# A change to a kernel

A Trainium2 kernel in raw Bass. Each change is traced through the code before it is run; then its result is given, and at the end why.

## The kernel

This version passes the check below. Parts that the changes do not touch are left out, as marked.

~~~python
from contextlib import ExitStack
import numpy as np
import concourse.bass as bass
from concourse import mybir
ALU = mybir.AluOpType
ACT = mybir.ActivationFunctionType
AX = mybir.AxisListType
F32, F16, BF16, I32 = mybir.dt.float32, mybir.dt.float16, mybir.dt.bfloat16, mybir.dt.int32
P = 128
NB, S, D = 32, 128, 256
NH, DH = 4, 64
NE, HID = 8, 1024
G = 4
NG = NB // G
NT = NB * S
CK = D // P
MK = HID // P
R = G * NH
GC = 3 * NH
ROW = D + 4
REGION = NT + P
RING = 3
TILES = 2 * NT // P + NE - 1
OUT = 2 * RING
SPARE = NE * REGION
PIECES = 2
WSCALE = 16.0
W1, W2 = CK * HID, MK * D
EPS = 1e-5
NEG = -1e30
SPLIT = {e - 1: (e,) for e in range(NE)}
C_IDENT = 0
C_TRI = C_IDENT + P
C_W8 = C_TRI + P
C_EBASE = C_W8 + NE
C_THR = C_EBASE + NE
C_TILE = C_THR + NB
C_TOK = C_TILE + TILES
C_LA = C_TOK + NB
C_LB = C_LA + 1
C_MM = C_LB + 1
C_RA = C_MM + 1
C_RB = C_RA + 1
C_F32 = C_RB + NH
B_IDENT = 0
B_MASK = B_IDENT + P
B_TRI = B_MASK + NH * P
B_ONES = B_TRI + P
B_BASE = B_ONES + P
C_BF = B_BASE + NE
def after(eng, sem, value):
    if isinstance(value, int) and value <= 0:
        return
    eng.wait_ge(sem, value)
def apart(eng, sem):
    eng.sem_inc(sem, 1)
def build(nc, x, ctx_n, ctx_t, gate_w_in, gate_b_in, gamma, rw_t, w1, w2, cf, cb, pad_rows, out):
    with ExitStack() as stack:
        def sb(name, shape, dt=F32):
            return stack.enter_context(nc.sbuf_tensor(name, shape, dt))
        def ps(name, shape, dt=F32):
            return stack.enter_context(nc.psum_tensor(name, shape, dt))
        def sem(name):
            return stack.enter_context(nc.semaphore(name))
        rows = nc.dram_tensor("rows", (SPARE + P, ROW), F32, kind="Internal").ap()
        wsplit = nc.dram_tensor("wsplit", (NE, P, 2 * (W1 + W2)), F16, kind="Internal").ap()
        cst = sb("cst", [P, C_F32])
        cbf = sb("cbf", [P, C_BF], BF16)
        ident = cst[:, C_IDENT:C_IDENT + P]
        tri = cst[:, C_TRI:C_TRI + P]
        tri_h = cbf[:, B_TRI:B_TRI + P].bitcast(F16)
        ones_h = cbf[:, B_ONES:B_ONES + P].bitcast(F16)
        base_h = cbf[:, B_BASE:B_BASE + NE].bitcast(F16)
        pad = sb("pad", [P, ROW])
        gate_w = sb("gate_w", [P, 3 * CK, GC])
        gate_b = sb("gate_b", [P, G, GC])
        gam = sb("gam", [P, D])
        rwT = sb("rwT", [P, CK, NE])
        mhalf = sb("mhalf", [P, R])
        xa = sb("xa", [P, NB, D])
        kT = [sb(f"kT{p}", [P, G, CK, P]) for p in range(3)]
        ctn = [sb(f"ctn{p}", [P, G, D]) for p in range(2)]
        vt = [sb(f"vt{p}", [P, G, NH, DH + 1]) for p in range(2)]
        st1 = sb("st1", [P, G, 6])
        mv1 = sb("mv1", [P, G, 2])
        ve1 = sb("ve1", [P, G])
        rs1 = sb("rs1", [P, G])
        nm1 = sb("nm1", [P, G])
        xn = sb("xn", [P, G, D])
        qT = [sb(f"qT{p}", [P, G, CK, P]) for p in range(2)]
        gsb = sb("gsb", [P, G, GC])
        ga = sb("ga", [P, G, NH])
        ge = sb("ge", [P, G, NH])
        gl_ = sb("gl_", [P, G, NH])
        lf = sb("lf", [P, G, NH])
        csb = sb("csb", [P, G, NH])
        at = sb("at", [P, G, 32])
        ms = sb("ms", [P, P])
        lA = sb("lA", [P, P])
        rM = sb("rM", [P, NH, P])
        mm_ = sb("mm", [P, G, NH])
        en = [sb(f"en{p}", [P, R]) for p in range(2)]
        dt_ = [sb(f"dt{i}", [P, 2, 512]) for i in range(2)]
# ... lines 104 to 117 left out
        rT = sb("rT", [P, G, CK, P])
        rowb = [sb(f"rowb{p}", [P, G, ROW]) for p in range(2)]
        lg = sb("lg", [P, G, NE])
        lg2 = sb("lg2", [P, G, NE])
        eq = sb("eq", [P, G, NE])
        key = sb("key", [P, G, NE])
        m1 = sb("m1", [P, G])
        m2 = sb("m2", [P, G])
        km1 = sb("km1", [P, G])
        km2 = sb("km2", [P, G])
        oh = sb("oh", [P, 2, G, NE])
        msk = [sb(f"msk{p}", [P, G + 1, NE], F16) for p in range(2)]
        sa = sb("sa", [P, 2, G, NE])
        d21 = sb("d21", [P, G])
        e21 = sb("e21", [P, G])
        den = sb("den", [P, G])
        c1 = sb("c1", [P, G])
        slot = [sb(f"slot{p}", [P, 2, G], I32) for p in range(2)]
        wring = sb("wring", [P, RING, 2 * (W1 + W2)], F16)
        wst = [wring[:, p, :].bitcast(F32) for p in range(2)]
        wcv1 = sb("wcv1", [P, 2 * (W1 + W2)], F16)
        wcv = [wring[:, 2, :], wcv1[:, :]]
        te3 = hn[:, :, :].rearrange("p r d -> p (r d)")[:, 0:NE * NB].rearrange("p (e j) -> p e j", e=NE)
        te = sb("te", [P, NE])
        ncnt = sb("ncnt", [P, NE])
        ctl = sb("ctl", [P, NE])
        wt = sb("wt", [P, NE])
        le, lw = (t[:, :, :].rearrange("p a n -> p (a n)")[:, 0:TILES * NE].rearrange("p (i e) -> p i e", e=NE)
                  for t in (dt_[0], ct[0]))
        idr = sb("idr", [P, TILES])
        etab = sb("etab", [P, TILES])
        ekey = sb("ekey", [P, TILES])
        adr = sb("adr", [P, TILES])
        ad2 = sb("ad2", [P, TILES])
        chg = sb("chg", [P, TILES])
        tab = sb("tab", [P, 3, TILES], I32)
        padr = sb("padr", [P, NE], I32)
        xrow = [sb(f"xrow{i}", [P, ROW]) for i in range(RING)]
        free = dt_[0][:, :, :].rearrange("p a n -> p (a n)")
        xT = [free[:, D * i:D * (i + 1)].bitcast(F16).rearrange("p (j n) -> p j n", j=2 * CK) for i in range(RING)]
        gf = [dt_[1][:, a, :] for a in range(2)]
        gh, gl = ([ct[0][:, i, :].bitcast(F16)[:, 4 * P * a:4 * P * (a + 1)].rearrange("p (m n) -> p m n", m=4)
                   for a in range(2)] for i in range(2))
        cw0 = sb("cwd", [P, 1])
        cw = [sb(f"cw{i}", [P, 1]) for i in range(OUT)]
        yc = free[:, D * RING:D * (RING + 1)]
        yo = ([ct[1][:, :, :].rearrange("p a n -> p (a n)")[:, D * i:D * (i + 1)] for i in range(4)]
              + [vt[0][:, :, :, :].rearrange("p b h d -> p (b h d)")[:, D * i:D * (i + 1)] for i in range(OUT - 4)])
        dst = [sb(f"dst{i}", [P, 1], I32) for i in range(OUT)]
        bank = [ps(f"bank{i}", [P, 512]) for i in range(8)]
        T0, T1, K0, K1, D0, D1, UB, SB = bank
        TB, KB, DB = [T0, T1], [K0, K1], [D0, D1]
        VB = [UB, UB, K0, K1]
        SF = SB[:, 0:G * GC]
        CS = SB[:, 64:64 + R]
        LG = SB[:, 96:96 + G * NE]
        RK = SB[:, 128:128 + G * NE]
# ... lines 175 to 179 left out
        s_prepg = sem("prepared_by_pool")
        s_x = [sem(f"x_loaded{g}") for g in range(NG)]
        s_k = [sem(f"keys_loaded{p}") for p in range(3)]
        s_c = [sem(f"ctx_loaded{p}") for p in range(2)]
# ... lines 184 to 221 left out
        s_x1 = sem("x1_ready")
        s_x1o = sem("x1_stored")
        s_bn2 = sem("x1_stats")
        s_mv2 = sem("x1_mean_var")
# ... lines 226 to 236 left out
        s_e21 = sem("router_exp")
        s_rank = sem("ranks_ready")
        s_sa = sem("slots_picked")
        s_slot = sem("slots_ready")
        s_me = sem("meta_steps")
        s_meta = sem("row_meta")
        s_sc = [sem(f"rows_scattered{p}") for p in range(2)]
        s_wh1 = sem("first_weights_high")
        s_wh2 = sem("second_weights_high")
        s_wl1 = sem("first_weights_low")
        s_wl2 = sem("second_weights_low")
        s_wo = [sem(f"weights_stored{p}") for p in range(2)]
        s_cnt = sem("counts_ready")
        s_tb = sem("table_steps")
        s_pr = sem("pad_rows_known")
        s_tab = sem("table_ready")
        s_pad = sem("pads_stored")
        s_xr = [sem(f"tile_loaded{i}") for i in range(RING)]
        s_wr1 = [sem(f"tile_first_weights{i}") for i in range(RING)]
        s_wr2 = [sem(f"tile_second_weights{i}") for i in range(RING)]
        s_xtp = sem("tile_transposed")
        s_xth = sem("tile_T_high")
        s_xtc = sem("tile_T_low")
        s_h = sem("hidden_ready")
        s_gf = sem("gelu_full")
        s_gh = sem("gelu_high")
        s_glo = sem("gelu_low")
        s_m2 = sem("out_half_done")
        s_cw0 = sem("row_weight_step")
        s_cw = sem("row_weight")
        s_yc = sem("out_cross_copied")
        s_yo = sem("out_ready")
        s_oa = sem("out_added")
        s_apart = {n: sem(f"waits_apart_{n}") for n in ("sp", "pe", "dve", "pool")}
        N_CST = 16 * 4
        NR = 10
        NM = 4
        def groups(step):
            def group(g):
                return g if 0 <= g < NG else None
            for t in range(-2, NG + 2):
                step(t, *(group(t + i) for i in (2, 1, 0, -1, -2)))
        def tiles(eng, tile):
            def spot(j, it):
                return OUT * it + j, j % RING, j, OUT // RING * it + j // RING
            for j in range(OUT):
                tile(*spot(j, 0))
            with eng.Fori(1, TILES // OUT) as it:
                for j in range(OUT):
                    tile(*spot(j, it))
            for j in range(TILES % OUT):
                tile(*spot(j, TILES // OUT))
        block = stack.enter_context(nc.Block())
        @block.sync
        def _(sp):
            def load_x(g):
                sp.dma_start(xa[:, G * g:G * (g + 1), :], x[:, G * g:G * (g + 1), :]).then_inc(s_x[g], 16)
            def load_k(g):
                after(sp, s_kq, 2 * (g - 2))
                sp.dma_start(kT[g % 3][:, :, :, :], ctx_t[:, G * g:G * (g + 1)]).then_inc(s_k[g % 3], 16)
            def load_c(g):
                after(sp, s_vc, g - 1)
                sp.dma_start(ctn[g % 2][:, :, :], ctx_n[:, G * g:G * (g + 1)]).then_inc(s_c[g % 2], 16)
            def load_w(e):
                after(sp, s_wl1, e - 1)
                after(sp, s_wl2, e - 1)
                p = e % 2
                sp.dma_start(wst[p][:, 0:W1].rearrange("p (c n) -> p c n", c=CK),
                             w1[e].rearrange("(c p) n -> p c n", p=P)).then_inc(s_wst[p], 16)
                sp.dma_start(wst[p][:, W1:W1 + W2].rearrange("p (m n) -> p m n", m=MK),
                             w2[e].rearrange("(m p) n -> p m n", p=P)).then_inc(s_wst[p], 16)
            def store_w(e):
                sp.wait_ge(s_wl1, e + 1)
                sp.wait_ge(s_wl2, e + 1)
                sp.dma_start(wsplit[e], wcv[e % 2]).then_inc(s_wo[e % 2], 16)
            def store_x1(g):
                sp.wait_ge(s_x1, g + 1)
                sp.dma_start(out[g * G * P:(g + 1) * G * P, :].rearrange("(b p) d -> p b d", p=P),
                             xa[:, G * g:G * (g + 1), :]).then_inc(s_x1o, 16)
            load_x(0)
            sp.dma_start(cst[:, :], cf).then_inc(s_cst, 16)
# ... lines 318 to 331 left out
            def step(T, k, n, t, m, l):
                if k is not None and k > 1:
                    load_k(k)
                    load_c(k)
                    if k + 1 < NG:
                        load_x(k + 1)
                for e in SPLIT.get(T - 1, ()):
                    store_w(e)
                    if e + 2 < NE:
                        load_w(e + 2)
                if l is not None:
                    store_x1(l)
            groups(step)
            def load_rows(i, k, it):
                after(sp, s_xtp, i - RING + 1)
                after(sp, s_cw, i - RING + 1)
                r = sp.value_load(tab[0:1, 1, bass.ds(i, 1)], min_val=0, max_val=SPARE)
                sp.dma_start(xrow[k][:, :], rows[bass.ds(r, P), :]).then_inc(s_xr[k], 16)
            def load_weights(i, k, it):
                e = sp.value_load(tab[0:1, 0, bass.ds(i, 1)], min_val=0, max_val=NE - 1)
                need = sp.value_load(tab[0:1, 2, bass.ds(i, 1)], min_val=0, max_val=1)
                w_e = wsplit[bass.ds(e, 1)].rearrange("o p n -> (o p) n")
                for half, s_free, s_loaded in ((0, s_h, s_wr1), (1, s_m2, s_wr2)):
                    after(sp, s_free, 2 * (i - RING + 1))
                    for part in range(PIECES):
                        n = 2 * W1 // PIECES
                        at = slice((half * PIECES + part) * n, (half * PIECES + part + 1) * n)
                        sp.dma_start(wring[:, k, at], w_e[:, at], cond=need).then_inc(s_loaded[k], 16)
            def tile(i, k, o, it):
                load_rows(i, k, it)
                if not (isinstance(i, int) and i < RING):
                    load_weights(i, k, it)
            sp.wait_ge(s_tab, 1)
            for p in range(2):
                sp.wait_ge(s_wo[p], 16 * NE // 2)
            for i in range(RING):
                load_weights(i, i, 0)
            for p in range(2):
                sp.wait_ge(s_sc[p], 16 * (2 * G * NG // 2 + 1))
            sp.wait_ge(s_pad, 16 * NE)
            tiles(sp, tile)
            sp.wait_ge(s_oa, 16 * TILES)
        @block.tensor
        def _(pe):
            pe.wait_ge(s_cst, N_CST)
            pe.wait_ge(s_gws, 1)
            def turn(g, h):
                if h == 0:
                    pe.wait_ge(s_xn, g + 1)
                    after(pe, s_scan, g)
                    after(pe, s_lA, g)
                else:
                    after(pe, s_mm, g)
                after(pe, s_rTc, 2 * (g - 3) + h + 1)
                for b2 in range(2):
                    for j in range(CK):
                        mm = pe.transpose(TB[h][:, (2 * b2 + j) * P:(2 * b2 + j + 1) * P],
                                          xn[:, 2 * h + b2, j * P:(j + 1) * P], ident)
                mm.then_inc(s_tq, 1)
            def gates(g):
                pe.wait_ge(s_k[g % 3], 16 * (g // 3 + 1))
                after(pe, s_lgc, g - 2)
                for b in range(G):
                    pe.wait_ge(s_qk, 2 * g + b // 2 + 1)
                    for j in range(2 * CK):
                        left = qT[g % 2][:, b, j, :] if j < CK else kT[g % 3][:, b, j - CK, :]
                        mm = pe.matmul(SF[:, b * GC:(b + 1) * GC], left, gate_w[:, j, :],
                                       start=(j == 0), stop=(j == 2 * CK - 1))
                mm.then_inc(s_gt, 1)
            def cumsum(g):
                pe.wait_ge(s_lf, g + 1)
                pe.matmul(CS, tri, lf[:, :, :], start=True, stop=True).then_inc(s_csp, 1)
            def decay_turn(g):
                pe.wait_ge(s_ax, g + 1)
                pe.transpose(T0[:, 0:P], at[:, :, :].rearrange("p b j -> p (b j)"), ident).then_inc(s_lt, 1)
            def max_turn(g):
                pe.wait_ge(s_scan, g + 1)
                pe.transpose(T1[:, 0:P], ms[:, :], ident).then_inc(s_mt, 1)
            def logd(g, h):
# ... lines 411 to 414 left out
                for b2 in range(2):
                    pe.matmul(DB[b2][:, :], cbf[:, B_IDENT:B_IDENT + P], cbf[:, B_MASK:B_MASK + NH * P],
                              start=True, stop=False)
                for b2 in range(2):
                    r0 = 32 * (2 * h + b2)
                    pe.matmul(DB[b2][:, :], lA[r0:r0 + 32, :], rM[r0:r0 + 32, :, :],
                              start=False, stop=True).then_inc(s_d, 1)
            def scores(g, h):
                if h == 0:
# ... lines 424 to 427 left out
                for b2 in range(2):
                    b = 2 * h + b2
                    for hp in range(2):
                        for par in range(2):
                            rows_ = slice(DH * par, DH * par + DH)
                            o = KB[par][:, (2 * b2 + hp) * P:(2 * b2 + hp + 1) * P]
                            mm = pe.matmul(o, kT[g % 3][rows_, b, hp, :], qT[g % 2][rows_, b, hp, :],
                                           start=True, stop=True)
                mm.then_inc(s_kq, 1)
            def values(g, b):
                pe.wait_ge(s_ct, 4 * g + 2 * (b // 2) + 2)
# ... lines 439 to 445 left out
                for h4 in range(NH):
                    c0 = (2 * (b % 2) + h4 // 2) * P
                    mm = pe.matmul(VB[b][:, h4 * (DH + 1):(h4 + 1) * (DH + 1)],
                                   ct[b // 2][:, h4 % 2, c0:c0 + P], vt[g % 2][:, b, h4, :],
                                   start=True, stop=True)
                mm.then_inc(s_pv, 1)
            def router_turn(g, h):
                pe.wait_ge(s_xn2, 2 * g + h + 1)
                if h == 0:
                    pe.wait_ge(s_scan, min(g + 3, NG))
                    pe.wait_ge(s_lA, min(g + 3, NG))
                else:
                    pe.wait_ge(s_mm, min(g + 3, NG))
                after(pe, s_rTc, 2 * (g - 1) + h + 1)
                for b2 in range(2):
                    for j in range(CK):
                        mm = pe.transpose(TB[h][:, (2 * b2 + j) * P:(2 * b2 + j + 1) * P],
                                          rowb[g % 2][:, 2 * h + b2, j * P:(j + 1) * P], ident)
                mm.then_inc(s_rt, 1)
            def logits(g):
                after(pe, s_sa, g)
                pe.wait_ge(s_csb, min(g + 3, NG))
                for b in range(G):
                    pe.wait_ge(s_rTc, 2 * g + b // 2 + 1)
                    for j in range(CK):
                        mm = pe.matmul(LG[:, b * NE:(b + 1) * NE], rT[:, b, j, :], rwT[:, j, :],
                                       start=(j == 0), stop=(j == CK - 1))
                mm.then_inc(s_lg, 1)
            def ranks(g):
                pe.wait_ge(s_msk, g + 1)
                after(pe, s_csb, min(g + 4, NG))
                q = msk[g % 2]
                pe.matmul(RK, tri_h, q[:, 1:G + 1, :], start=True, stop=False, skip_group_check=True)
                for n in range(G):
                    mm = pe.matmul(RK[:, n * NE:], ones_h, q[:, 0:G - n, :], start=False,
                                   stop=(n == G - 1), skip_group_check=True)
                mm.then_inc(s_rank, 1)
            def step(T, k, n, t, m, l):
                if t is not None:
                    if t == 0:
                        pe.wait_ge(s_cbf, 16)
                    logd(t, 0)
                if n is not None:
                    turn(n, 0)
                if l is not None:
                    logits(l)
                if t is not None:
                    scores(t, 0)
                if n is not None:
                    turn(n, 1)
                if t is not None:
                    logd(t, 1)
                if n is not None:
                    gates(n)
                if t is not None:
                    scores(t, 1)
                    values(t, 0)
                if n is not None:
                    cumsum(n)
                if t is not None:
                    values(t, 1)
                if n is not None:
                    decay_turn(n)
                if l is not None:
                    ranks(l)
                if t is not None:
                    values(t, 2)
                if n is not None:
                    max_turn(n)
                if t is not None:
                    values(t, 3)
                if m is not None:
                    router_turn(m, 0)
                    router_turn(m, 1)
            groups(step)
            pe.wait_ge(s_cum, NG)
            pe.matmul(T0[:, 0:NE], ones_h, msk[NG % 2][:, 0, :], start=True, stop=True).then_inc(s_cnt, 1)
            XP, YP, HPS = SB, [K0, K1, UB], [D0, D1]
            xp = XP[:, 0:CK * P]
            def turn(i, k, it):
                pe.wait_ge(s_xr[k], 16 * (it + 1))
                after(pe, s_xtc, i)
                for j in range(CK):
                    mm = pe.transpose(xp[:, j * P:(j + 1) * P], xrow[k][:, j * P:(j + 1) * P], ident)
                mm.then_inc(s_xtp, 1)
            def hidden(i, k, it, a):
                if a == 0:
                    pe.wait_ge(s_wr1[k], 16 * PIECES * (it + 1))
                    pe.wait_ge(s_xtc, i + 1)
                after(pe, s_gf, 2 * i + a - 1)
                after(pe, s_gh, 2 * i + a - 1)
                for m4 in range(4):
                    m = 4 * a + m4
                    o = HPS[a][:, m4 * P:(m4 + 1) * P]
                    for c in range(CK):
                        hi = wring[:, k, c * HID + m * P:c * HID + (m + 1) * P]
                        lo = wring[:, k, W1 + c * HID + m * P:W1 + c * HID + (m + 1) * P]
                        pe.matmul(o, hi, xT[k][:, c, :], start=(c == 0), stop=False)
                        pe.matmul(o, hi, xT[k][:, CK + c, :], start=False, stop=False)
                        mm = pe.matmul(o, lo, xT[k][:, c, :], start=False, stop=(c == CK - 1))
                mm.then_inc(s_h, 1)
            def output(i, k, it, a):
                if a == 0:
                    pe.wait_ge(s_wr2[k], 16 * PIECES * (it + 1))
                pe.wait_ge(s_gh, 2 * i + a + 1)
                pe.wait_ge(s_glo, 2 * i + a + 1)
                if a == 0:
                    after(pe, s_yo, i - RING + 1)
                for m4 in range(4):
                    w = 2 * W1 + (4 * a + m4) * 2 * D
                    pe.matmul(YP[k][:, 0:2 * D], gh[a][:, m4, :], wring[:, k, w:w + 2 * D],
                              start=(a == 0 and m4 == 0), stop=False, skip_group_check=True)
                    mm = pe.matmul(YP[k][:, D:2 * D], gl[a][:, m4, :], wring[:, k, w:w + D],
                                   start=False, stop=(a == 1 and m4 == 3), skip_group_check=True)
                mm.then_inc(s_m2, 1)
            def tile(i, k, o, it):
                hidden(i, k, it, 0)
                if not (isinstance(i, int) and i == 0):
                    output(i - 1, (k - 1) % RING, it, 1)
                hidden(i, k, it, 1)
                if not (isinstance(i, int) and i == TILES - 1):
                    turn(i + 1, (k + 1) % RING, it + (k + 1) // RING)
                output(i, k, it, 0)
            pe.wait_ge(s_sa, NG)
            turn(0, 0, 0)
            tiles(pe, tile)
            output(TILES - 1, (TILES - 1) % RING, 0, 1)
        @block.scalar
        def _(act):
            act.preload_act_table_set("natural_log_exp_and_others")
            act.wait_ge(s_cst, N_CST)
            def x_norm(g):
                act.wait_ge(s_nm1, g + 1)
                after(act, s_tq, 2 * g)
                for b in range(G):
                    ins = act.activation(xn[:, b, :], xa[:, G * g + b, :], ACT.Identity, bias=nm1[:, b:b + 1],
                                         scale=rs1[:, b:b + 1])
                ins.then_inc(s_xn, 1)
            def turned(g, h):
                act.wait_ge(s_tq, 2 * g + h + 1)
                if h == 0:
                    after(act, s_kq, 2 * (g - 1))
                act.activation(qT[g % 2][:, 2 * h:2 * h + 2, :, :],
                               TB[h][:, :].rearrange("p (b j n) -> p b j n", b=2, j=CK), ACT.Copy).then_inc(s_qk, 1)
            def log_sigmoid(g):
                act.wait_ge(s_gb, g + 1)
                act.activation(ga[:, :, :], gsb[:, :, NH:2 * NH], ACT.Abs).then_inc(s_ga, 1)
                act.wait_ge(s_ga, g + 1)
                act.activation(ge[:, :, :], ga[:, :, :], ACT.Exp, scale=-1.0).then_inc(s_ge, 1)
                act.wait_ge(s_ge, g + 1)
                after(act, s_lf, g)
                act.activation(gl_[:, :, :], ge[:, :, :], ACT.Ln, bias=1.0).then_inc(s_gl, 1)
            def rows_left(g):
                act.wait_ge(s_scan, g + 1)
                after(act, s_d, 4 * g)
                act.activation(lA[:, :], T0[:, 0:P], ACT.Identity, bias=cst[:, C_LB:C_LB + 1],
                               scale=cst[:, C_LA:C_LA + 1]).then_inc(s_lA, 1)
            def floor(g):
                act.wait_ge(s_mm, g + 1)
                after(act, s_n, 5 * (g - 1))
                act.activation(en[g % 2][:, :], mm_[:, :, :].rearrange("p b h -> p (b h)"), ACT.Exp, scale=-1.0
                               ).then_inc(s_en, 1)
            def decay(g, b):
                act.wait_ge(s_d, 4 * g + b + 1)
                after(act, s_ct, 4 * (g - 1) + 2 * (b // 2) + 2)
                act.activation(dt_[b // 2][:, :, (b % 2) * 2 * P:(b % 2 + 1) * 2 * P],
                               DB[b % 2][:, :].rearrange("p (a n) -> p a n", a=2), ACT.Exp).then_inc(s_dt, 1)
# ... lines 613 to 620 left out
            def weights_high(e):
                p = e % 2
                act.wait_ge(s_wst[p], 32 * (e // 2 + 1))
                after(act, s_wo[p], 16 * (e // 2))
                act.activation(wcv[p][:, 0:W1], wst[p][:, 0:W1], ACT.Copy, scale=WSCALE).then_inc(s_wh1, 1)
                act.activation(wcv[p][:, 2 * W1:].rearrange("p (m k n) -> p m k n", m=MK, k=2)[:, :, 0, :],
                               wst[p][:, W1:W1 + W2].rearrange("p (m n) -> p m n", m=MK), ACT.Copy, scale=WSCALE
                               ).then_inc(s_wh2, 1)
            def router_turned(g, h):
                act.wait_ge(s_rt, 2 * g + h + 1)
                if h == 0:
                    after(act, s_lg, g)
                act.activation(rT[:, 2 * h:2 * h + 2, :, :],
                               TB[h][:, :].rearrange("p (b j n) -> p b j n", b=2, j=CK), ACT.Copy).then_inc(s_rTc, 1)
            def router_exp(g):
                act.wait_ge(s_d21, g + 1)
                after(act, s_me, NM * g)
                act.activation(e21[:, :], d21[:, :], ACT.Exp).then_inc(s_e21, 1)
            def step(T, k, n, t, m, l):
                if t is not None:
                    decay(t, 0)
                    decay(t, 1)
                if n is not None:
                    turned(n, 0)
                    turned(n, 1)
                if t is not None:
                    decay(t, 2)
                    decay(t, 3)
                if n is not None:
                    log_sigmoid(n)
                if t is not None:
                    values(t, 0)
                    values(t, 1)
                if l is not None:
                    router_exp(l)
                if n is not None:
                    rows_left(n)
                if t is not None:
                    values(t, 2)
                    values(t, 3)
                if n is not None:
                    floor(n)
                if k is not None:
                    x_norm(k)
                if m is not None:
                    router_turned(m, 0)
                    router_turned(m, 1)
                for e in SPLIT.get(T, ()):
                    weights_high(e)
# ... lines 670 to 672 left out
            for e in range(NE):
                r = act.value_load(padr[0:1, e:e + 1], min_val=e * REGION, max_val=e * REGION + NT)
                act.dma_start(rows[bass.ds(r, P), :], pad[:, :]).then_inc(s_pad, 16)
            act.wait_ge(s_prepg, 4)
            act.wait_ge(s_n, 5 * NG)
            act.activation(en[0][:, 0:1], mhalf[:, 0:1], ACT.Gelu)
            HPS, YP = [D0, D1], [K0, K1, UB]
            def gelu(i, a):
                act.wait_ge(s_h, 2 * i + a + 1)
                after(act, s_glo, 2 * i + a - 1)
                act.activation(gf[a], HPS[a][:, :], ACT.Gelu, scale=1.0 / WSCALE).then_inc(s_gf, 1)
                after(act, s_m2, 2 * i + a - 1)
                act.activation(gh[a][:, :, :], HPS[a][:, :].rearrange("p (m n) -> p m n", m=4), ACT.Gelu,
                               scale=1.0 / WSCALE).then_inc(s_gh, 1)
            def cross(i, k, o):
                act.wait_ge(s_m2, 2 * i + 2)
                act.wait_ge(s_cw, i + 1)
                after(act, s_yo, i)
                act.activation(yc, YP[k][:, D:2 * D], ACT.Copy, scale=cw[o][:, :]).then_inc(s_yc, 1)
            def tile(i, k, o, it):
                gelu(i, 0)
                if not (isinstance(i, int) and i == 0):
                    cross(i - 1, (k - 1) % RING, (o - 1) % OUT)
                gelu(i, 1)
            act.wait_ge(s_ct, 4 * NG)
            tiles(act, tile)
            cross(TILES - 1, (TILES - 1) % RING, (TILES - 1) % OUT)
        @block.vector
        def _(dve):
            w8 = cst[:, C_W8:C_W8 + NE].unsqueeze(1).to_broadcast([P, G, NE])
            def spread(t):
                return t.unsqueeze(2).to_broadcast([P, G, NE])
            def x_stats(g):
                dve.wait_ge(s_x[g], 16)
                for b in range(G):
                    dve.bn_stats(st1[:, b, :], xa[:, G * g + b, :]).then_inc(s_bn1, 1)
            def x_moments(g):
                after(dve, s_ve1, g)
                for b in range(G):
                    dve.wait_ge(s_bn1, G * g + b + 1)
                    dve.bn_aggr(mv1[:, b, :], st1[:, b, :]).then_inc(s_mv1, 1)
            def x_shift(g):
                dve.wait_ge(s_rs1, g + 1)
                after(dve, s_xn, g)
                dve.scalar_tensor_tensor(nm1[:, :], mv1[:, :, 0], -1.0, rs1[:, :], ALU.mult, ALU.mult
                                         ).then_inc(s_nm1, 1)
            def x1_stats(g, b):
                dve.wait_ge(s_x1, g + 1)
                dve.bn_stats(st2[:, b, :], xa[:, G * g + b, :]).then_inc(s_bn2, 1)
            def x1_moments(g, b):
                if b == 0:
                    after(dve, s_ve2, g)
                dve.wait_ge(s_bn2, G * g + b + 1)
                dve.bn_aggr(mv2[:, b, :], st2[:, b, :]).then_inc(s_mv2, 1)
# ... lines 727 to 734 left out
            def head_norm(g):
                dve.wait_ge(s_hrs, g + 1)
                dve.tensor_tensor(hn[:, :, :].rearrange("p b (h d) -> p (b h) d", h=NH), u[:, :, 0:DH],
                                  hrs[:, :].unsqueeze(2).to_broadcast([P, R, DH]), ALU.mult).then_inc(s_hn, 1)
            def head_gamma(g):
                dve.wait_ge(s_hn, g + 1)
                dve.tensor_tensor(hn[:, :, :], hn[:, :, :], gam[:, :].unsqueeze(1).to_broadcast([P, G, D]),
                                  ALU.mult).then_inc(s_tg, 1)
            def residual(g):
                dve.wait_ge(s_tg, g + 1)
                xg = xa[:, G * g:G * (g + 1), :]
                dve.tensor_tensor(xg, xg, hn[:, :, :], ALU.add).then_inc(s_x1, 1)
            def scores(g, h, par):
                dve.wait_ge(s_kq, 2 * g + h + 1)
                dve.wait_ge(s_dt, 4 * g + 2 * h + 2)
                after(dve, s_pv, 4 * (g - 1) + 2 * h + 2)
                dve.scalar_tensor_tensor(ct[h][:, par, :], KB[par][:, :], DH ** -0.5, dt_[h][:, par, :],
                                         ALU.mult, ALU.mult).then_inc(s_ct, 1)
# ... lines 753 to 761 left out
            def gates_biased(g):
                dve.wait_ge(s_gt, g + 1)
                after(dve, s_ga, g)
                after(dve, s_vc, g)
                dve.tensor_tensor(gsb[:, :, :], SF.rearrange("p (b j) -> p b j", b=G), gate_b[:, :, :], ALU.add
                                  ).then_inc(s_gb, 1)
            def log_forget(g):
                dve.wait_ge(s_gb, g + 1)
                dve.wait_ge(s_gl, g + 1)
                after(dve, s_csp, g)
                dve.scalar_tensor_tensor(lf[:, :, :], gsb[:, :, NH:2 * NH], 0.0, gl_[:, :, :], ALU.min, ALU.subtract
                                         ).then_inc(s_lf, 1)
            def decay_in(g):
                dve.wait_ge(s_csp, g + 1)
                cs = CS.rearrange("p (b h) -> p b h", b=G)
                after(dve, s_lt, g)
                dve.tensor_tensor(at[:, :, 0:2 * NH].rearrange("p b (k h) -> p b k h", k=2),
                                  gsb[:, :, 0:NH].unsqueeze(2).to_broadcast([P, G, 2, NH]),
                                  cs.unsqueeze(2).to_broadcast([P, G, 2, NH]), ALU.subtract).then_inc(s_ax, 1)
            def cumsum_copy(g):
                pass
            def cummax(g):
                dve.wait_ge(s_lt, g + 1)
                after(dve, s_mt, g)
                dve.tensor_tensor_scan(ms[:, :], T0[:, 0:P], cst[:, C_MM:C_MM + 1].to_broadcast([P, P]), -3e38,
                                       ALU.max, ALU.mult).then_inc(s_scan, 1)
            def rows_right(g):
                dve.wait_ge(s_scan, g + 1)
                after(dve, s_d, 4 * g)
                dve.scalar_tensor_tensor(rM[:, :, :], ms[:, :].unsqueeze(1).to_broadcast([P, NH, P]),
                                         cst[:, C_RA:C_RA + 1],
                                         cst[:, C_RB:C_RB + NH].unsqueeze(2).to_broadcast([P, NH, P]),
                                         ALU.add, ALU.mult).then_inc(s_rM, 1)
            def max_token(g):
                dve.wait_ge(s_mt, g + 1)
                dve.wait_ge(s_csb, g + 1)
                after(dve, s_en, g)
                dve.tensor_tensor(mm_[:, :, :], T1[:, 0:P].rearrange("p (b j) -> p b j", b=G)[:, :, NH:2 * NH],
                                  csb[:, :, :], ALU.add).then_inc(s_mm, 1)
# ... lines 801 to 851 left out
            def slots(g):
                dve.wait_ge(s_rank, g + 1)
                dve.tensor_tensor(sa[:, :, :, :].rearrange("p k b e -> p k (b e)"),
                                  oh[:, :, :, :].rearrange("p k b e -> p k (b e)"),
                                  RK.unsqueeze(1).to_broadcast([P, 2, G * NE]), ALU.mult).then_inc(s_sa, 1)
# ... lines 857 to 902 left out
            x_stats(0)
            dve.memset(at[:, :, :], 0.0)
            dve.wait_ge(s_gw, 16)
            dve.tensor_tensor(gate_w[:, CK:2 * CK, :], gate_w[:, CK:2 * CK, :], gate_w[:, 2 * CK:3 * CK, :], ALU.add
# ... lines 907 to 913 left out
            def step(T, k, n, t, m, l):
                def if_m(f, *a):
                    if m is not None:
                        f(m, *a)
                def if_l(f, *a):
                    if l is not None:
                        f(l, *a)
# ... lines 921 to 955 left out
                if n is not None:
                    log_forget(n)
                if k is not None and k > 0:
                    x_stats(k)
                if n is not None:
# ... lines 961 to 963 left out
                if_l(meta, 0)
                if k is not None and k > 0:
                    x_moments(k)
                if_l(slots)
# ... lines 968 to 974 left out
                if_l(meta, 3)
                if k is not None and k > 0:
                    x_shift(k)
                if_l(meta, 4)
# ... lines 979 to 986 left out
            step = [0]
            def link(ins):
                step[0] += 1
                ins.then_inc(s_tb, 1)
                dve.wait_ge(s_tb, step[0])
            i_b = cst[:, C_TILE:C_TILE + TILES]
            dve.wait_ge(s_cnt, 1)
            dve.wait_ge(s_rTc, 2 * NG)
            dve.tensor_copy(padr[:, :], T0[:, 0:NE]).then_inc(s_pr, 1)
            link(dve.tensor_tensor(ncnt[:, :], T0[:, 0:NE], cst[:, C_EBASE:C_EBASE + NE], ALU.subtract))
            link(dve.tensor_tensor(te3[:, :, :], ncnt[:, :].unsqueeze(2).to_broadcast([P, NE, NB]),
                                   cst[:, C_THR:C_THR + NB].unsqueeze(1).to_broadcast([P, NE, NB]), ALU.is_gt))
            link(dve.reduce_sum(te[:, :], te3[:, :, :], AX.X))
            link(dve.tensor_tensor_scan(ctl[:, :], te[:, :], te[:, :], 0.0, ALU.add, ALU.bypass))
            link(dve.tensor_scalar(wt[:, :], te[:, :], -1.0, float(REGION // P), ALU.mult, ALU.add))
            link(dve.tensor_tensor(le[:, :, :], i_b.unsqueeze(2).to_broadcast([P, TILES, NE]),
                                   ctl[:, :].unsqueeze(1).to_broadcast([P, TILES, NE]), ALU.is_ge))
            link(dve.reduce_sum(idr[:, :], le[:, :, :], AX.X))
            link(dve.tensor_scalar(etab[:, :], idr[:, :], float(NE - 1), None, ALU.min))
            link(dve.tensor_tensor(lw[:, :, :], le[:, :, :], wt[:, :].unsqueeze(1).to_broadcast([P, TILES, NE]),
                                   ALU.mult))
            link(dve.reduce_sum(adr[:, :], lw[:, :, :], AX.X))
            link(dve.tensor_tensor(ad2[:, :], adr[:, :], i_b, ALU.add))
            link(dve.tensor_scalar(adr[:, :], ad2[:, :], float(SPARE // P), float(P), ALU.min, ALU.mult))
            link(dve.memset(chg[:, 0:RING], 1.0))
            link(dve.tensor_tensor(chg[:, RING:TILES], etab[:, RING:TILES], etab[:, 0:TILES - RING], ALU.not_equal))
            link(dve.tensor_copy(tab[:, 0, :], etab[:, :]))
            link(dve.tensor_scalar(ekey[:, :], etab[:, :], -1.0, float(NE), ALU.mult, ALU.add))
            link(dve.tensor_copy(tab[:, 1, :], adr[:, :]))
            dve.tensor_copy(tab[:, 2, :], chg[:, :]).then_inc(s_tab, 1)
            YP = [K0, K1, UB]
            xp = SB[:, 0:CK * P].rearrange("p (j n) -> p j n", j=CK)
            def copies(i, k, o):
                dve.wait_ge(s_xtp, i + 1)
                after(dve, s_h, 2 * (i - RING + 1))
                dve.tensor_copy(xT[k][:, 0:CK, :], xp).then_inc(s_xth, 1)
                dve.wait_ge(s_xth, i + 1)
                dve.tensor_tensor(xT[k][:, CK:2 * CK, :], xp, xT[k][:, 0:CK, :], ALU.subtract).then_inc(s_xtc, 1)
                after(dve, s_yo, i - OUT + 1)
                after(dve, s_yc, i - OUT + 1)
                after(dve, s_cw, i)
                dve.tensor_scalar(cw0[:, :], xrow[k][:, D + 3:D + 4], ekey[:, bass.ds(i, 1)],
                                  xrow[k][:, D + 1:D + 2], ALU.is_equal, ALU.mult).then_inc(s_cw0, 1)
                dve.wait_ge(s_cw0, i + 1)
                after(dve, s_oa, 16 * (i - OUT + 1))
                dve.tensor_copy(dst[o][:, :], xrow[k][:, D:D + 1].bitcast(I32))
                dve.tensor_tensor(cw[o][:, :], cw0[:, :], xrow[k][:, D + 2:D + 3], ALU.add).then_inc(s_cw, 1)
            def low(i, a):
                dve.wait_ge(s_gf, 2 * i + a + 1)
                dve.wait_ge(s_gh, 2 * i + a + 1)
                after(dve, s_m2, 2 * i + a - 1)
                dve.tensor_tensor(gl[a][:, :, :], gf[a].rearrange("p (m n) -> p m n", m=4),
                                  gh[a][:, :, :], ALU.subtract).then_inc(s_glo, 1)
            def sum_up(i, k, o):
                dve.wait_ge(s_yc, i + 1)
                after(dve, s_oa, 16 * (i - OUT + 1))
                dve.scalar_tensor_tensor(yo[o], YP[k][:, 0:D], cw[o][:, 0:1], yc, ALU.mult, ALU.add
                                         ).then_inc(s_yo, 1)
            def tile(i, k, o, it):
                low(i, 0)
                if not (isinstance(i, int) and i == 0):
                    sum_up(i - 1, (k - 1) % RING, (o - 1) % OUT)
                if not (isinstance(i, int) and i == TILES - 1):
                    copies(i + 1, (k + 1) % RING, (o + 1) % OUT)
                low(i, 1)
            copies(0, 0, 0)
            tiles(dve, tile)
            sum_up(TILES - 1, (TILES - 1) % RING, (TILES - 1) % OUT)
        @block.gpsimd
        def _(pool):
# ... lines 1057 to 1060 left out
            def x_rstd(g):
                pool.wait_ge(s_mv1, G * (g + 1))
                pool.tensor_scalar(ve1[:, :], mv1[:, :, 1], EPS, None, ALU.add).then_inc(s_ve1, 1)
                pool.wait_ge(s_ve1, g + 1)
                after(pool, s_xn, g)
                after(pool, s_nm1, g)
                pool.tensor_tensor(rs1[:, :], ve1[:, :], mhalf[:, 0:G], ALU.pow).then_inc(s_rs1, 1)
            def x1_rstd(g):
                pool.wait_ge(s_mv2, G * (g + 1))
                pool.tensor_scalar(ve2[:, :], mv2[:, :, 1], EPS, None, ALU.add).then_inc(s_ve2, 1)
                pool.wait_ge(s_ve2, g + 1)
                after(pool, s_xn2, 2 * g)
                pool.tensor_tensor(rs2[:, :], ve2[:, :], mhalf[:, 0:G], ALU.pow).then_inc(s_rs2, 1)
            def centre(g):
# ... lines 1075 to 1077 left out
                after(pool, s_pv, 4 * (g - 1))
                pool.tensor_tensor(vt[p][:, :, :, 0:DH], ctn[p][:, :, :].rearrange("p b (h d) -> p b h d", h=NH),
                                   gsb[:, :, 2 * NH:GC].unsqueeze(3).to_broadcast([P, G, NH, DH]),
                                   ALU.subtract).then_inc(s_vc, 1)
            def head_rstd(g):
                pool.wait_ge(s_n, 5 * g + 5)
                after(pool, s_hn, g)
                pool.tensor_tensor(hrs[:, :], hv[:, :], mhalf[:, :], ALU.pow).then_inc(s_hrs, 1)
            def scatter(g, b):
# ... lines 1087 to 1090 left out
                for k in range(2):
                    pool.indirect_dma_start(
                        out=rows[:, :], out_offset=bass.IndirectOffsetOnAxis(ap=slot[g % 2][:, k, b:b + 1], axis=0),
                        in_=rowb[g % 2][:, b, :], in_offset=None).then_inc(s_sc[g % 2], 16)
            x_rstd(0)
# ... lines 1096 to 1098 left out
            def step(T, k, n, t, m, l):
                if n is not None:
                    centre(n)
                if m is not None:
                    x1_rstd(m)
                if k is not None and k > 0:
                    x_rstd(k)
                if l is not None:
                    scatter(l, 0)
                    scatter(l, 1)
                if t is not None:
                    head_rstd(t)
                if l is not None:
                    scatter(l, 2)
                    scatter(l, 3)
            groups(step)
            pool.wait_ge(s_x1o, 16 * NG)
            pool.wait_ge(s_sc[1], 16 * (2 * G * NG // 2 + 1))
            def tile(i, k, o, it):
                pool.wait_ge(s_yo, i + 1)
                pool.wait_ge(s_cw, i + 1)
                after(pool, s_oa, 16 * i)
                apart(pool, s_apart["pool"])
                pool.indirect_dma_start(
                    out=out[:, :], out_offset=bass.IndirectOffsetOnAxis(ap=dst[o][:, 0:1], axis=0),
                    in_=yo[o], in_offset=None, compute_op=ALU.add).then_inc(s_oa, 16)
            tiles(pool, tile)
            pool.wait_ge(s_oa, 16 * TILES)
def constants():
    part = np.arange(P)
# ... lines 1129 to 1132 left out
    cf[:, C_EBASE:C_EBASE + NE] = REGION * np.arange(NE)
    cf[:, C_THR:C_THR + NB] = P * np.arange(NB)
    cf[:, C_TILE:C_TILE + TILES] = np.arange(TILES)
    cf[:, C_TOK:C_TOK + NB] = P * np.arange(NB)[None] + part[:, None]
# ... lines 1137 to 1147 left out
    cb[:, B_MASK:B_MASK + NH * P] = np.tile(np.where(part[None] < part[:, None], NEG, 0.0), (1, NH))
# ... lines 1149 to 1182 left out
def kernel(**inputs):
# ... lines 1184 to 1187 left out
    for name, a in laid_out(inputs).items():
        a = np.ascontiguousarray(a)
        arrays[f"in_{name}"] = a
        args.append(nc.dram_tensor(f"in_{name}", a.shape, mybir.dt.from_np(a.dtype), kind="ExternalInput").ap())
    out = nc.dram_tensor("out", (NT + P, D), F32, kind="ExternalOutput").ap()
# ... lines 1193 to 1196 left out
~~~

## The check

Each version is built for the chip and then run in the instruction-level simulator with its race detector on. The run must end, and the outputs must be finite and agree with the reference within bounds. A version can fail by a data race, a semaphore race, a deadlock, NaN or inf, wrong values, a read of memory that it has not written, or a refusal by the build. The simulator fills memory that was never written with NaN and refuses most reads of bytes that still belong to an earlier tile.

## Change 1, to the kernel above

~~~diff
--- before.py
+++ after.py
@@ -77,9 +77,13 @@
         gam = sb("gam", [P, D])
         rwT = sb("rwT", [P, CK, NE])
         mhalf = sb("mhalf", [P, R])
-        xa = sb("xa", [P, NB, D])
-        kT = [sb(f"kT{p}", [P, G, CK, P]) for p in range(3)]
-        ctn = [sb(f"ctn{p}", [P, G, D]) for p in range(2)]
+        wall = sb("wall", [P, NE, 2 * (W1 + W2)], F16)
+        early = wall[:, NE // 2:NE, :].bitcast(F32).rearrange("p e n -> p (e n)")
+        xa = early[:, 0:NB * D].rearrange("p (b d) -> p b d", d=D)
+        kT = [early[:, NB * D + p * G * D:NB * D + (p + 1) * G * D].rearrange("p (b j n) -> p b j n", b=G, j=CK)
+              for p in range(3)]
+        ctn = [early[:, NB * D + (3 + p) * G * D:NB * D + (4 + p) * G * D].rearrange("p (b d) -> p b d", b=G)
+               for p in range(2)]
         vt = [sb(f"vt{p}", [P, G, NH, DH + 1]) for p in range(2)]
         st1 = sb("st1", [P, G, 6])
         mv1 = sb("mv1", [P, G, 2])
@@ -133,10 +137,8 @@
         den = sb("den", [P, G])
         c1 = sb("c1", [P, G])
         slot = [sb(f"slot{p}", [P, 2, G], I32) for p in range(2)]
-        wring = sb("wring", [P, RING, 2 * (W1 + W2)], F16)
-        wst = [wring[:, p, :].bitcast(F32) for p in range(2)]
-        wcv1 = sb("wcv1", [P, 2 * (W1 + W2)], F16)
-        wcv = [wring[:, 2, :], wcv1[:, :]]
+        wst = [wall[:, p, :].bitcast(F32) for p in range(2)]
+        wcv = [wall[:, 2 + p, :] for p in range(2)]
         te3 = hn[:, :, :].rearrange("p r d -> p (r d)")[:, 0:NE * NB].rearrange("p (e j) -> p e j", e=NE)
         te = sb("te", [P, NE])
         ncnt = sb("ncnt", [P, NE])
@@ -252,8 +254,8 @@
         s_tab = sem("table_ready")
         s_pad = sem("pads_stored")
         s_xr = [sem(f"tile_loaded{i}") for i in range(RING)]
-        s_wr1 = [sem(f"tile_first_weights{i}") for i in range(RING)]
-        s_wr2 = [sem(f"tile_second_weights{i}") for i in range(RING)]
+        s_wr1 = [sem(f"tile_first_weights{i}") for i in range(OUT)]
+        s_wr2 = [sem(f"tile_second_weights{i}") for i in range(OUT)]
         s_xtp = sem("tile_transposed")
         s_xth = sem("tile_T_high")
         s_xtc = sem("tile_T_low")
@@ -278,7 +280,7 @@
                 step(t, *(group(t + i) for i in (2, 1, 0, -1, -2)))
         def tiles(eng, tile):
             def spot(j, it):
-                return OUT * it + j, j % RING, j, OUT // RING * it + j // RING
+                return OUT * it + j, j % RING, j, it
             for j in range(OUT):
                 tile(*spot(j, 0))
             with eng.Fori(1, TILES // OUT) as it:
@@ -286,6 +288,8 @@
                     tile(*spot(j, it))
             for j in range(TILES % OUT):
                 tile(*spot(j, TILES // OUT))
+        def it_rows(o, it):
+            return OUT // RING * it + o // RING
         block = stack.enter_context(nc.Block())
         @block.sync
         def _(sp):
@@ -347,24 +351,27 @@
                 after(sp, s_cw, i - RING + 1)
                 r = sp.value_load(tab[0:1, 1, bass.ds(i, 1)], min_val=0, max_val=SPARE)
                 sp.dma_start(xrow[k][:, :], rows[bass.ds(r, P), :]).then_inc(s_xr[k], 16)
-            def load_weights(i, k, it):
+            def load_weights(i, o, it):
                 e = sp.value_load(tab[0:1, 0, bass.ds(i, 1)], min_val=0, max_val=NE - 1)
                 need = sp.value_load(tab[0:1, 2, bass.ds(i, 1)], min_val=0, max_val=1)
                 w_e = wsplit[bass.ds(e, 1)].rearrange("o p n -> (o p) n")
+                place = wall[:, bass.ds(e, 1), :].rearrange("p o n -> p (o n)")
                 for half, s_free, s_loaded in ((0, s_h, s_wr1), (1, s_m2, s_wr2)):
-                    after(sp, s_free, 2 * (i - RING + 1))
+                    after(sp, s_free, 2 * (i - OUT + 1))
                     for part in range(PIECES):
                         n = 2 * W1 // PIECES
                         at = slice((half * PIECES + part) * n, (half * PIECES + part + 1) * n)
-                        sp.dma_start(wring[:, k, at], w_e[:, at], cond=need).then_inc(s_loaded[k], 16)
+                        sp.dma_start(place[:, at], w_e[:, at], cond=need).then_inc(s_loaded[o], 16)
             def tile(i, k, o, it):
                 load_rows(i, k, it)
-                if not (isinstance(i, int) and i < RING):
-                    load_weights(i, k, it)
+                if not (isinstance(i, int) and i >= TILES - OUT + RING):
+                    j = o + OUT - RING
+                    load_weights(i + OUT - RING, j % OUT, it + j // OUT)
             sp.wait_ge(s_tab, 1)
+            sp.wait_ge(s_x1o, 16 * NG)
             for p in range(2):
                 sp.wait_ge(s_wo[p], 16 * NE // 2)
-            for i in range(RING):
+            for i in range(OUT - RING):
                 load_weights(i, i, 0)
             for p in range(2):
                 sp.wait_ge(s_sc[p], 16 * (2 * G * NG // 2 + 1))
@@ -528,48 +535,54 @@
                 for j in range(CK):
                     mm = pe.transpose(xp[:, j * P:(j + 1) * P], xrow[k][:, j * P:(j + 1) * P], ident)
                 mm.then_inc(s_xtp, 1)
-            def hidden(i, k, it, a):
+            def hidden(i, k, o, it, e, a):
                 if a == 0:
-                    pe.wait_ge(s_wr1[k], 16 * PIECES * (it + 1))
+                    pe.wait_ge(s_wr1[o], 16 * PIECES * (it + 1))
                     pe.wait_ge(s_xtc, i + 1)
                 after(pe, s_gf, 2 * i + a - 1)
                 after(pe, s_gh, 2 * i + a - 1)
                 for m4 in range(4):
                     m = 4 * a + m4
-                    o = HPS[a][:, m4 * P:(m4 + 1) * P]
+                    h = HPS[a][:, m4 * P:(m4 + 1) * P]
                     for c in range(CK):
-                        hi = wring[:, k, c * HID + m * P:c * HID + (m + 1) * P]
-                        lo = wring[:, k, W1 + c * HID + m * P:W1 + c * HID + (m + 1) * P]
-                        pe.matmul(o, hi, xT[k][:, c, :], start=(c == 0), stop=False)
-                        pe.matmul(o, hi, xT[k][:, CK + c, :], start=False, stop=False)
-                        mm = pe.matmul(o, lo, xT[k][:, c, :], start=False, stop=(c == CK - 1))
+                        hi = weights(e, c * HID + m * P, P)
+                        lo = weights(e, W1 + c * HID + m * P, P)
+                        pe.matmul(h, hi, xT[k][:, c, :], start=(c == 0), stop=False)
+                        pe.matmul(h, hi, xT[k][:, CK + c, :], start=False, stop=False)
+                        mm = pe.matmul(h, lo, xT[k][:, c, :], start=False, stop=(c == CK - 1))
                 mm.then_inc(s_h, 1)
-            def output(i, k, it, a):
+            def output(i, k, o, it, e, a):
                 if a == 0:
-                    pe.wait_ge(s_wr2[k], 16 * PIECES * (it + 1))
+                    pe.wait_ge(s_wr2[o], 16 * PIECES * (it + 1))
                 pe.wait_ge(s_gh, 2 * i + a + 1)
                 pe.wait_ge(s_glo, 2 * i + a + 1)
                 if a == 0:
                     after(pe, s_yo, i - RING + 1)
                 for m4 in range(4):
                     w = 2 * W1 + (4 * a + m4) * 2 * D
-                    pe.matmul(YP[k][:, 0:2 * D], gh[a][:, m4, :], wring[:, k, w:w + 2 * D],
+                    pe.matmul(YP[k][:, 0:2 * D], gh[a][:, m4, :], weights(e, w, 2 * D),
                               start=(a == 0 and m4 == 0), stop=False, skip_group_check=True)
-                    mm = pe.matmul(YP[k][:, D:2 * D], gl[a][:, m4, :], wring[:, k, w:w + D],
+                    mm = pe.matmul(YP[k][:, D:2 * D], gl[a][:, m4, :], weights(e, w, D),
                                    start=False, stop=(a == 1 and m4 == 3), skip_group_check=True)
                 mm.then_inc(s_m2, 1)
+            def expert(i):
+                return pe.value_load(tab[0:1, 0, bass.ds(i, 1)], min_val=0, max_val=NE - 1)
+            def weights(e, at, n):
+                return wall[:, bass.ds(e, 1), at:at + n].rearrange("p o n -> p (o n)")
             def tile(i, k, o, it):
-                hidden(i, k, it, 0)
+                e = expert(i)
+                hidden(i, k, o, it, e, 0)
                 if not (isinstance(i, int) and i == 0):
-                    output(i - 1, (k - 1) % RING, it, 1)
-                hidden(i, k, it, 1)
+                    output(i - 1, (k - 1) % RING, (o - 1) % OUT, it, expert(i - 1), 1)
+                hidden(i, k, o, it, e, 1)
                 if not (isinstance(i, int) and i == TILES - 1):
-                    turn(i + 1, (k + 1) % RING, it + (k + 1) // RING)
-                output(i, k, it, 0)
+                    turn(i + 1, (k + 1) % RING, it_rows(o + 1, it))
+                output(i, k, o, it, e, 0)
             pe.wait_ge(s_sa, NG)
+            pe.wait_ge(s_tab, 1)
             turn(0, 0, 0)
             tiles(pe, tile)
-            output(TILES - 1, (TILES - 1) % RING, 0, 1)
+            output(TILES - 1, (TILES - 1) % RING, (TILES - 1) % OUT, 0, expert(TILES - 1), 1)
         @block.scalar
         def _(act):
             act.preload_act_table_set("natural_log_exp_and_others")
@@ -1008,8 +1021,8 @@
             link(dve.reduce_sum(adr[:, :], lw[:, :, :], AX.X))
             link(dve.tensor_tensor(ad2[:, :], adr[:, :], i_b, ALU.add))
             link(dve.tensor_scalar(adr[:, :], ad2[:, :], float(SPARE // P), float(P), ALU.min, ALU.mult))
-            link(dve.memset(chg[:, 0:RING], 1.0))
-            link(dve.tensor_tensor(chg[:, RING:TILES], etab[:, RING:TILES], etab[:, 0:TILES - RING], ALU.not_equal))
+            link(dve.memset(chg[:, 0:1], 1.0))
+            link(dve.tensor_tensor(chg[:, 1:TILES], etab[:, 1:TILES], etab[:, 0:TILES - 1], ALU.not_equal))
             link(dve.tensor_copy(tab[:, 0, :], etab[:, :]))
             link(dve.tensor_scalar(ekey[:, :], etab[:, :], -1.0, float(NE), ALU.mult, ALU.add))
             link(dve.tensor_copy(tab[:, 1, :], adr[:, :]))
~~~

### Trace

1. The hunks in order.
- Hunk 1: `xa`, the three `kT` and the two `ctn` become F32 views, through `early`, of experts 4 to 7 of a new `wall` [P, 8, 8192] F16.
- Hunk 2: `wring` and `wcv1` go; `wst` is `wall` 0 and 1, `wcv` is `wall` 2 and 3.
- Hunk 3: `s_wr1` and `s_wr2` grow from 3 to 6 semaphores each.
- Hunks 4 and 5: `spot` gives plain `it`; `it_rows(o, it)` is new.
- Hunk 6: SP loads weights into `wall[:, bass.ds(e, 1), :]`, signals by `o`, runs three tiles ahead of the rows and waits for `s_x1o`.
- Hunk 7: PE reads the expert number into a register and addresses `wall` with it; it also waits for `s_tab`.
- Hunk 8: `chg` is 1 at tile 0 and wherever `etab` differs from the previous tile.

2. Extents. `2 * (W1 + W2)` is 8192 F16, or 16 KiB, so `wall` is 128 KiB. `early` has 4 x 4096 = 16384 floats. `xa` takes 0..8191, `kT` 8192..11263 and `ctn` 11264..13311. Nothing overlaps and the last index is below 16384. The start offset is a multiple of 4 bytes. The views `wst` and `wcv` lie in experts 0 to 3, apart from `early`.

3. Space. Removed: 32 + 12 + 8 + 48 + 16 = 116 KiB. Added: 128 KiB. Growth is 12 KiB. The printed remaining tensors, with `ct`, `hn` and `u` at their evident sizes, come to about 74 KiB, giving about 202 KiB against roughly 208 KiB usable. Lines 104 to 117 are left out, so the exact total cannot be formed; a small build risk stays open.

4. Can a weight load overwrite `xa`, `kT` or `ctn` while something still reads them? SP first passes `sp.wait_ge(s_tab, 1)` and `sp.wait_ge(s_x1o, 16 * NG)`. The second is all eight stores of 16 each, so the DMA readers of `xa` are finished. `s_tab` comes from DVE after `dve.wait_ge(s_cnt, 1)`, and `s_cnt` comes from a PE matmul placed after `groups(step)`. PE's last `router_turn` waited for `s_xn2` at 16, so the normalised rows of group 7 had been produced from `xa`. `kT` is read by PE in `gates` and `scores`, whose results (`s_gt`, `s_kq`) DVE consumed earlier. `ctn` is read by Pool in `centre`, signalled by `s_vc`; the wait in PE `values` is in left-out lines, but `vt` cannot reach the PV matmul without it. The chain closes on the printed waits apart from that one.

5. Are the staging slots free when experts 0 to 3 are loaded? SP waits for `s_wo[p]` at 16 * 4 = 64 on both parities, so every store from `wcv` has landed. Each store waited for `s_wl1` and `s_wl2`, the ends of the low-part computation (`weights_low` is left out) that reads `wst`. `wsplit` is complete for the same reason.

6. Is each expert resident when used, and never reloaded under a reader? `etab[i]` counts the entries of `ctl` at or below `i`, capped at 7. `ctl` is a running sum, so `etab` never falls. With te = 9, 10, ..., `chg` is 1 at tiles 0, 9, 19 and so on. Each expert therefore has exactly one needed load, at its first tile, into a place not read before. An expert with no tiles is skipped over. Padding tiles have `etab` = 7, and if expert 7 has no rows the change to 7 still triggers its load.

7. Does PE wait for a load signalled on another tile's semaphore? Tile 12 with expert 1 relies on the load of tile 9, signalled on `s_wr1[3]`. PE waited for that in `hidden` of tile 9 at 32 * 2 = 64, and for `s_wr2[3]` in `output` of tile 9. PE visits every tile's waits in program order, so the arrival is established.

8. Load coverage. Before the loop, `range(OUT - RING)` loads 0, 1, 2. SP tile `i` loads `i + 3` on `(o + 3) % 6`. The first six tiles load 3..8. `Fori(1, 11)` has `i` = 6..65 and loads 9..68. The tail is `i` = 66..70; the test `i >= 68` skips the last three, so 69 and 70 are loaded. All 71 tiles are covered once, and the highest `tab` index is 70.

9. Semaphore counts. Per tile each semaphore gets 2 pieces x 16 = 32. Tile `i` = 6*it + o waits for 32 * (it + 1), which is right for reuse every six tiles. The passing code already counts every tile although `cond` may be 0, so a skipped DMA increments. Can the load of tile i+6 fill tile i's count? It waits for `s_h >= 2 * (i + 1)` and `s_m2 >= 2 * (i + 1)`, which come after PE's waits of tile i. No foreign increment can meet the wait.

10. Row counts. `turn(i + 1, ..., it_rows(o + 1, it))` gives 2*it + (o+1)//3. For i = 5 that is 2, and tile 6 is the third load of `xrow[0]`, so 48 is needed; the wait is 16 * 3. At i = 65, it = 10, o = 5: 20 + 2 = 22, and 66 // 3 = 22. At i = 69, it = 11, o = 3: 22 + 1 = 23, and 70 // 3 = 23.

11. Deadlock. SP at tile i waits for `s_m2 >= 2 * (i - 2)`, the end of tile i-3. `output(i-3, ..., 1)` is in PE tile i-2, after `hidden(i-2, 0)`. That needs rows and weights of i-2, issued by SP before, so there is no cycle. PE's new `s_tab` wait follows its own `s_cnt` increment, which is what DVE needs.

12. A skipped load is new in one respect: its named destination is the place of the current expert. With tiles 0 to 8 on expert 0, SP tile 0 names `wall` 0 for tile 3 with `need` = 0 while PE may be reading it. Earlier the named place was always free. No bytes move, so no real conflict exists; only a detector that charged skipped DMAs with their writes would object. The Trainium skill does not say how a skipped DMA is counted.

13. Operand legality on PE. `weights(e, at, n)` leaves a [128, n] F16 operand with step 1, offset by e * 8192 elements, at an even byte address inside `wall`. The dimension merged by `rearrange` has size 1. K = 128 partitions and outputs of at most 512 columns in one bank are unchanged. `bass.ds(e, 1)` is bounded by 0..7. `tab` row 0 is written and waited for through `link` before `s_tab`. About 48 different constants are added to the register per tile. How the builder spends registers on these, and whether it merges a size-1 dimension over a narrower slice, is not shown; that is residual build risk.

14. Names. `hidden` now calls its bank slice `h`, so it does not rebind parameter `o`. `expert` and `weights` are defined before the first call. `output(TILES - 1, ..., 1)` has a = 1 and never uses its `it` of 0. The `tile` functions of ACT, DVE and Pool do not use `it`.

15. Weighing. No printed line gives a race, a wrong count or a stale weight. The riskiest access is the load into experts 4 to 7 over `xa`, `kT` and `ctn`, closed by `sp.wait_ge(s_x1o, 16 * NG)` together with `sp.wait_ge(s_tab, 1)`. What remains is space, the register-addressed matmul operands and the counting of skipped DMAs. The forecast is that the version passes.

Verdict before the run: it passes the check (chance of passing: 68 in 100).

### Result

The version passed the check. It also gave the right result on a Trainium2 chip.

## Why change 1 passed

A near version failed with a data race:

~~~text
RaceCondition: Single-core race (core 0)
WRITE(wall) without proper synchronization with prior op WRITE(wall) that updates tile_first_weights0 to 16, but this WRITE only waited on tile_first_weights0 >= 0. Both are SDMA packets (numbered per (queue, engine) ring, over the whole run, in the order their producers registered them): prior is packets on HWDGE queue of SP (qSPDynamicHW) engines 0,1,2,3,4,5,6,7,8,9,10,11,12,13,14,15 (#63 on engine 0); current is packets on HWDGE queue of SP (qSPDynamicHW) engines 0,1,2,3,4,5,6,7,8,9,10,11,12,13,14,15 (#67 on engine 0): same ring (engine 0), but no packet from #63 up to (not including) #67 c [cut]
[cut]
~~~

From that version to this one:

~~~diff
--- before.py
+++ after.py
@@ -1022,6 +1022,6 @@
             link(dve.tensor_tensor(ad2[:, :], adr[:, :], i_b, ALU.add))
             link(dve.tensor_scalar(adr[:, :], ad2[:, :], float(SPARE // P), float(P), ALU.min, ALU.mult))
-            link(dve.memset(chg[:, 0:RING], 1.0))
-            link(dve.tensor_tensor(chg[:, RING:TILES], etab[:, RING:TILES], etab[:, 0:TILES - RING], ALU.not_equal))
+            link(dve.memset(chg[:, 0:1], 1.0))
+            link(dve.tensor_tensor(chg[:, 1:TILES], etab[:, 1:TILES], etab[:, 0:TILES - 1], ALU.not_equal))
             link(dve.tensor_copy(tab[:, 0, :], etab[:, :]))
             link(dve.tensor_scalar(ekey[:, :], etab[:, :], -1.0, float(NE), ALU.mult, ALU.add))
~~~

`wall` gives each expert one fixed place, so a tile needs a load only when its expert differs from the previous tile's. The fragile point is two needed loads of one expert: both write `wall[:, bass.ds(e, 1), :]` and nothing orders them. For tiles 0 to 5, `after(sp, s_free, 2 * (i - OUT + 1))` waits for nothing. `memset(chg[:, 0:1], 1.0)` and the comparison of `etab[:, 1:TILES]` with `etab[:, 0:TILES - 1]` prevent this. `etab` never falls, so each expert has at most one load with `need` = 1.

The near version kept `chg[:, 0:RING]` at 1 and compared three tiles back. If tiles 0 and 1 share an expert, both load it. The message shows two `wall` writes on SP's queue. The prior one raises `tile_first_weights0` to 16 and the later one waited for 0. That semaphore belongs to tile 0's first half, and #63 to #67 is likely the four DMAs of one tile, so the pair is likely the first pieces of tiles 0 and 1.

The old flag suited `wring`, where tile i reuses the slot of tile i-3 and tiles 0 to 2 have separate slots. The rule that two DMAs on one queue are ordered only by the completion semaphore comes from the Trainium skill's DMA page. Both writes carry the same `wsplit` bytes; harm on a chip was not run.

The trace in hindsight. Step 6 decided it: `etab` never falls and `chg` marks only each expert's first tile. Step 15 ranks the overlay of `xa`, `kT` and `ctn` as riskiest, while the near run points to step 6.

Step 13 is false in "About 48 different constants": there are 48 calls of `weights` per tile, but 32 starts in `hidden` and 8 in `output`, so 40 distinct ones.

Step 3's "about 74 KiB" used guessed sizes, and lines 104 to 117 are left out. Steps 4 and 5 lean on the left-out lines of `values` and `weights_low`. The result settles the open doubts for this build and these inputs: the space fits, the register-addressed operands build, and the skipped loads of step 12 raised no race.

To carry over. When a buffer changes from ring slots to one place per key, recheck the flag that skips reloads: unless waits order each reload behind the earlier load and its readers, it must compare with the previous user of that place, or two DMAs write the same bytes without a completion wait between them.
